# A change to a kernel

A Trainium2 kernel in Tile for eight cores. Each change is traced through the code before it is run; then its result is given, and at the end why.

## The inputs

From the reference program:

~~~python
kernel_name = 'mk_decoder_postln_d1_seqx_r2_952c42'
~~~

The reference program's inputs, by name, type and shape, before any split over the cores:

~~~text
x: bfloat16 [16, 512, 512]
ctx_1024: bfloat16 [16, 512, 512]
L0_attn_Wqkv: bfloat16 [1536, 512]
L0_attn_Wout: bfloat16 [512, 512]
L0_attn_Wgate: bfloat16 [512, 512]
L0_attn_bgate: bfloat16 [512]
L0_attn_decay_param: bfloat16 [16]
L0_ffn_w_gate: bfloat16 [1536, 512]
L0_ffn_w_up: bfloat16 [1536, 512]
L0_ffn_w_down: bfloat16 [512, 1536]
~~~

## The kernel

This version passes the check below.

~~~python
import numpy as np
import ml_dtypes
import concourse.bass as bass
import concourse.tile as tile
from concourse import mybir
from concourse.libnrt import (
    TRN2_NUM_CORES_PER_NODE,
    PhysicalAddress,
    get_dma_mask_from_physical,
    logical_to_physical_core_id,
)
BF = mybir.dt.bfloat16
F32 = mybir.dt.float32
I16 = mybir.dt.int16
U16 = mybir.dt.uint16
ALU = mybir.AluOpType
ACT = mybir.ActivationFunctionType
AX = mybir.AxisListType
NODE = TRN2_NUM_CORES_PER_NODE
PIECES = tuple((i, 1) for i in range(8))
GROUPS = [list(range(8))]
QMAX = 32767.0
def input_shard_spec():
    ax = ("core_a", "core_b", "hbm")
    return {
        "x": (ax, None, None),
        "ctx_1024": (ax, None, None),
        "L0_ffn_w_gate": (ax, None),
        "L0_ffn_w_up": (ax, None),
        "L0_ffn_w_down": (None, ax),
    }
def _plan(node):
    phys = [logical_to_physical_core_id(lg, node, trn_type="TRN2") for lg in range(NODE)]
    return {phys[lg]: (lg % 8, phys[lg - lg % 8]) for lg in range(NODE)}
def _consts():
    ident = np.eye(128, dtype=np.float32)
    p = np.arange(128)
    bones = (p[:, None] // 32 == p[None, :] // 32).astype(np.float32)
    lt = np.zeros((128, 4, 128), np.float32)
    for d in range(4):
        e = p[None, :] + 128 * d - p[:, None]
        lt[:, d, :] = np.where(e >= 0, 0.9 ** np.maximum(e, 0), 0.0)
    return np.concatenate([ident, bones, lt.reshape(128, 512)], axis=1)
def kernel(tc, ins, outs):
    nc = tc.nc
    v, s, g, pe, sy = nc.vector, nc.scalar, nc.gpsimd, nc.tensor, nc.sync
    x, ctx = ins["x"], ins["ctx_1024"]
    wqkv, wout, wgate = ins["L0_attn_Wqkv"], ins["L0_attn_Wout"], ins["L0_attn_Wgate"]
    bgate, decp = ins["L0_attn_bgate"], ins["L0_attn_decay_param"]
    fg, fu, fd = ins["L0_ffn_w_gate"], ins["L0_ffn_w_up"], ins["L0_ffn_w_down"]
    out = outs[0]
    cdram = nc.inline_tensor(_consts().astype(ml_dtypes.bfloat16), name="cbf")
    idf = nc.inline_tensor(np.eye(128, dtype=np.float32), name="cf32")
    wd_dram = nc.dram_tensor("wd_bounce", [192, 512], BF)
    gath = nc.dram_tensor("gath", [1024, 4096], BF)
    from contextlib import ExitStack
    es = ExitStack()
    with es:
        cp = es.enter_context(tc.sbuf_pool(name="const", bufs=1))
        ps_ = tc.psum_pool(name="psum", bufs=1)
        ps = ps_.__enter__()
        def mm_ps(name="mm"):
            return ps.tile([128, 512], F32, name=name, tag="mm", bufs=5)
        def tr_ps(shape, dt=BF):
            return ps.tile(shape, dt, name="trp", tag="tr", bufs=2)
        wp_ = tc.sbuf_pool(name="wts", bufs=1, side="right")
        W = wp_.__enter__()
        cb = cp.tile([128, 768], BF, name="cb")
        idn = cp.tile([128, 128], F32, name="idn")
        ones4 = cp.tile([4, 128], F32, name="ones4")
        mhalf = cp.tile([128, 8], F32, name="mhalf")
        x_tok = cp.tile([128, 8, 512], BF, name="x_tok")
        x2 = cp.tile([128, 8, 512], BF, name="x2")
        xq = W.tile([128, 4, 1024], BF, name="xq")
        eg = W.tile([128, 8, 768], BF, name="eg")
        eu = W.tile([128, 8, 768], BF, name="eu")
        ed = cp.tile([128, 6144], BF, name="ed")
        mg = W.tile([128, 768], BF, name="mg")
        mu = W.tile([128, 768], BF, name="mu")
        ap_ = tc.sbuf_pool(name="attn", bufs=1)
        A = ap_.__enter__()
        wq_nat = A.tile([128, 12, 512], BF, name="wq_nat")
        wg_nat = A.tile([128, 4, 512], BF, name="wg_nat")
        wo_nat = A.tile([128, 4, 512], BF, name="wo_nat")
        gu = A.tile([96, 4, 512], BF, name="gu")
        dn = A.tile([128, 4, 192], BF, name="dn")
        bg4 = A.tile([4, 128], BF, name="bg4")
        dc4 = A.tile([4, 4], BF, name="dc4")
        ct = A.tile([128, 8, 512], BF, name="ct")
        xr = x[:, :, :].flatten().rearrange("(t p f) -> p t f", p=128, f=512)
        wqr = wqkv[:, :].rearrange("(m p) f -> p m f", p=128)
        s.dma_start(out=gu[:, 0:2, :], in_=fg[:, :].rearrange("(t p) f -> p t f", p=96))
        sy.dma_start(out=cb[:, 0:128], in_=cdram[:, 0:128])
        s.dma_start(out=dc4[:], in_=decp[:].rearrange("(m p) -> m p", p=4))
        sy.dma_start(out=x_tok[:, 0:4, :], in_=xr[:, 0:4, :])
        sy.dma_start(out=wq_nat[:, 4:8, :], in_=wqr[:, 4:8, :])
        sy.dma_start(out=wq_nat[:, 8:12, :], in_=wqr[:, 8:12, :])
        sy.dma_start(out=wq_nat[:, 0:4, :], in_=wqr[:, 0:4, :])
        sy.dma_start(out=bg4[:], in_=bgate[:].rearrange("(m p) -> m p", p=128))
        sy.dma_start(out=cb[:, 128:768], in_=cdram[:, 128:768])
        sy.dma_start(out=gu[:, 2:4, :], in_=fu[:, :].rearrange("(t p) f -> p t f", p=96))
        sy.dma_start(out=x_tok[:, 4:8, :], in_=xr[:, 4:8, :])
        sy.dma_start(out=wg_nat[:], in_=wgate[:, :].rearrange("(m p) f -> p m f", p=128))
        sy.dma_start(out=ct[:], in_=ctx[:, :, :].flatten().rearrange("(t p f) -> p t f", p=128, f=512))
        sy.dma_start(out=dn[:], in_=fd[:, :].rearrange("(t p) f -> p t f", p=128))
        sy.dma_start(out=wo_nat[:], in_=wout[:, :].rearrange("(m p) f -> p m f", p=128))
        sy.dma_start(out=idn[:], in_=idf[:, :])
        ident, bones, lt = cb[:, 0:128], cb[:, 128:256], cb[:, 256:768]
        s.preload_act_table_set("natural_log_exp_and_others")
        g.memset(ones4[:], 1.0)
        g.memset(mhalf[:], -0.5)
        LN6 = 13.815510557964274
        tiny = A.tile([128, 2], F32, name="tiny")
        g.memset(tiny[:, 0:1], 1e-30)
        g.memset(tiny[:, 1:2], LN6)
        onr = A.tile([1, 512], BF, name="onr")
        g.memset(onr[:], 1.0)
        c2t = ct
        for t in range(8):
            g.tensor_tensor(c2t[:, t, :], ct[:, t, :], ct[:, t, :], ALU.mult)
        xT = [A.tile([128, 4, 512], BF, name=f"xT{b}") for b in range(2)]
        wqT = A.tile([128, 12, 4, 128], BF, name="wqT")
        wgT = A.tile([128, 4, 4, 128], BF, name="wgT")
        woT = A.tile([128, 4, 4, 128], BF, name="woT")
        cols = A.tile([128, 4], F32, name="cols")
        dec = A.tile([128, 4], F32, name="dec")
        outT = [A.tile([128, 4, 512], BF, name=f"outT{b}") for b in range(2)]
        vT = [A.tile([128, 4, 512], BF, name=f"vT{b}") for b in range(2)]
        o2 = vT
        def cpy(eng, dst, src):
            if eng is s:
                s.copy(dst, src)
            else:
                v.tensor_copy(dst, src)
        def transpose_group(dst, srcs, eng):
            w = srcs[0].shape[0]
            pt = tr_ps([128, len(srcs) * w])
            for i, a in enumerate(srcs):
                pe.transpose(pt[:, i * w : (i + 1) * w], a, ident[0 : a.shape[0], 0 : a.shape[0]])
            cpy(eng, dst, pt[:])
        def do_xT(b, c2, eng):
            srcs = [x_tok[:, 4 * b + t, (2 * c2 + c) * 128 : (2 * c2 + c + 1) * 128] for c in range(2) for t in range(4)]
            transpose_group(xT[b][:, 2 * c2 : 2 * c2 + 2, :].rearrange("p a b -> p (a b)"), srcs, eng)
        def do_wT(dst, nat, m2, eng):
            srcs = [nat[:, m, c * 128 : (c + 1) * 128] for m in (2 * m2, 2 * m2 + 1) for c in range(4)]
            transpose_group(dst[:, 2 * m2 : 2 * m2 + 2].rearrange("p a b c -> p (a b c)"), srcs, eng)
        def do_wo(c2, eng):
            srcs = [wo_nat[:, o, (2 * c2 + c) * 128 : (2 * c2 + c + 1) * 128] for c in range(2) for o in range(4)]
            transpose_group(woT[:, 2 * c2 : 2 * c2 + 2].rearrange("p a b c -> p (a b c)"), srcs, eng)
        def do_cols():
            dcb = A.tile([4, 128], BF, name="dcb")
            g.tensor_copy(dcb[:].rearrange("p (a b) -> p a b", b=32), dc4[:].unsqueeze(2).to_broadcast([4, 4, 32]))
            pcol = tr_ps([128, 4])
            pe.transpose(pcol[:], dcb[:], ident[0:4, 0:4])
            s.activation(dec[:], pcol[:], ACT.Exp, scale=-1.0)
            v.tensor_scalar(dec[:], dec[:], 1.0, None, ALU.add)
            v.reciprocal(dec[:], dec[:])
            v.tensor_scalar(dec[:], dec[:], 1e-8, None, ALU.max)
        def do_bg():
            pcol = tr_ps([128, 4])
            pe.transpose(pcol[:], bg4[:], ident[0:4, 0:4])
            v.tensor_copy(cols[:], pcol[:])
        def quant(src, P, n, dst):
            nb = n // 32
            mx = A.tile([P, nb], F32, name=f"mx{P}", bufs=2)
            rc = A.tile([P, nb], F32, name=f"rc{P}", bufs=2)
            wi = A.tile([P, n], I16, name=f"wi{P}", bufs=2)
            b3 = src.rearrange("p (a b) -> p a b", b=32)
            v.tensor_reduce(mx[:], b3, AX.X, ALU.max, apply_absolute_value=True)
            v.tensor_scalar(mx[:], mx[:], 1.0 / 7.0, 1e-12, ALU.mult, ALU.max)
            v.reciprocal(rc[:], mx[:])
            w3 = wi[:].rearrange("p (a b) -> p a b", b=32)
            v.tensor_tensor(w3, b3, rc[:].unsqueeze(2).to_broadcast([P, nb, 32]), ALU.mult)
            v.tensor_tensor(dst.rearrange("p (a b) -> p a b", b=32), w3, mx[:].unsqueeze(2).to_broadcast([P, nb, 32]), ALU.mult)
        guq = A.tile([96, 4, 512], BF, name="guq")
        dnq = A.tile([128, 768], BF, name="dnq")
        wdT = A.tile([96, 2, 512], BF, name="wdT")
        def do_gu(wsel, mine):
            pt = tr_ps([128, 4, 192])
            for c in range(4):
                for t in range(2):
                    pe.transpose(pt[:, c, t * 96 : (t + 1) * 96], guq[:, 2 * wsel + t, c * 128 : (c + 1) * 128], ident[0:96, 0:96])
            v.tensor_copy(
                mine[:].rearrange("p (i c k) -> p c i k", c=4, k=12),
                pt[:].rearrange("p c (i k) -> p c i k", k=12),
            )
        def do_dn():
            pt = tr_ps([96, 2, 512])
            for t in range(2):
                for h in range(4):
                    pe.transpose(pt[:, t, h * 128 : (h + 1) * 128], dnq[:, h * 192 + t * 96 : h * 192 + (t + 1) * 96], ident)
            v.tensor_copy(wdT[:], pt[:])
            sy.dma_start(out=wd_dram[:, :].rearrange("(t p) f -> p t f", p=96), in_=wdT[:])
        def proj(b, m):
            p_ = mm_ps()
            for c in range(4):
                pe.matmul(p_[:], wqT[:, m, c, :], xT[b][:, c, :], start=(c == 0), stop=(c == 3))
            return p_
        def phi(p_, nm):
            e = A.tile([128, 512], BF, name="e", bufs=3)
            r = A.tile([128, 512], BF, name="r", bufs=3)
            o = A.tile([128, 512], BF, name=nm, bufs=3)
            s.activation(e[:], p_[:], ACT.Exp)
            s.activation(r[:], p_[:], ACT.Relu)
            v.tensor_scalar(e[:], e[:], 1.0, None, ALU.min)
            v.tensor_tensor(o[:], e[:], r[:], ALU.add)
            return o
        def att_a(b, j, mid_pe=None):
            kT = phi(proj(b, 4 + j), "kT")
            pv = proj(b, 8 + j)
            s.copy(vT[b][:, j, :], pv[:])
            if mid_pe:
                mid_pe()
            qT = phi(proj(b, j), "qT")
            kv = A.tile([128, 512], BF, name="kv", bufs=2)
            rkv = A.tile([128, 512], BF, name="rkv", bufs=2)
            rks = A.tile([128, 512], BF, name="rks", bufs=2)
            qk = A.tile([128, 512], BF, name="qk", bufs=2)
            qr = A.tile([128, 512], BF, name="qr", bufs=3)
            db = dec[:, j : j + 1].to_broadcast([128, 512])
            v.tensor_tensor_scan(rks[:], db, kT[:], 0.0, ALU.mult, ALU.add)
            v.tensor_tensor(qk[:], qT[:], rks[:], ALU.mult)
            v.tensor_tensor(kv[:], kT[:], vT[b][:, j, :], ALU.mult)
            v.tensor_tensor_scan(rkv[:], db, kv[:], 0.0, ALU.mult, ALU.add)
            v.tensor_tensor(qr[:], qT[:], rkv[:], ALU.mult)
            return qk, qr
        def att_b(b, j, qk, qr):
            pd = ps.tile([128, 512], F32, name="pd", tag="pd", bufs=1)
            pe.matmul(pd[:], bones, qk[:], start=True, stop=True)
            ld = A.tile([128, 512], F32, name="ld", bufs=2)
            rd = A.tile([128, 512], BF, name="rd", bufs=2)
            s.activation(ld[:], pd[:], ACT.Ln, bias=tiny[:, 0:1])
            s.activation(rd[:], ld[:], ACT.Exp, scale=-1.0)
            v.tensor_scalar(rd[:], rd[:], 1e6, None, ALU.min)
            v.tensor_tensor(outT[b][:, j, :], rd[:], qr[:], ALU.mult)
        def gate(b, m):
            pg = mm_ps()
            for c in range(4):
                pe.matmul(pg[:], wgT[:, m, c, :], outT[b][:, c, :], start=(c == 0), stop=(c == 3))
            gt = A.tile([128, 512], BF, name="gt", bufs=3)
            s.activation(gt[:], pg[:], ACT.Sigmoid, bias=cols[:, m : m + 1])
            d = A.tile([128, 512], BF, name="d", bufs=2)
            v.tensor_tensor(d[:], outT[b][:, m, :], vT[b][:, m, :], ALU.subtract)
            v.tensor_tensor(d[:], d[:], gt[:], ALU.mult)
            v.tensor_tensor(o2[b][:, m, :], d[:], vT[b][:, m, :], ALU.add)
        def q_gu(t):
            quant(gu[:, t, :], 96, 512, guq[:, t, :])
        r1 = wq_nat
        def do_r1(T):
            t = T % 4
            pr = mm_ps()
            for d_ in range(t + 1):
                pe.matmul(pr[:], lt[:, d_ * 128 : (d_ + 1) * 128], c2t[:, T - d_, :], start=(d_ == 0), stop=(d_ == t))
            s.activation(r1[:, T, :], pr[:], ACT.Identity, bias=1.0)
        with tc.manual_schedule(engines={mybir.EngineType.Activation, mybir.EngineType.PE}):
            do_xT(0, 0, v)
            do_xT(0, 1, s)
            do_cols()
            do_wT(wqT, wq_nat, 2, v)
            q_gu(0)
            do_wT(wqT, wq_nat, 4, s)
            q_gu(1)
            extra = {
                0: lambda: (do_wT(wqT, wq_nat, 3, v), do_wT(wqT, wq_nat, 5, s), do_wT(wqT, wq_nat, 1, v)),
                1: lambda: (do_xT(1, 0, s), do_xT(1, 1, v)),
                2: lambda: (do_bg(), do_wT(wgT, wg_nat, 0, s), do_r1(0), do_r1(1)),
                3: lambda: (do_wT(wgT, wg_nat, 1, s), do_r1(2), do_r1(3)),
                4: lambda: (do_wo(0, s), do_gu(0, mg), do_r1(4)),
                5: lambda: (do_wo(1, s), do_gu(1, mu), do_r1(5)),
                6: lambda: (do_dn(), do_r1(6), do_r1(7)),
            }
            pend = None
            for n in range(8):
                b, j = n // 4, n % 4
                if n == 0:
                    st_ = att_a(b, j, lambda: do_wT(wqT, wq_nat, 0, v))
                else:
                    st_ = att_a(b, j)
                if n in (1, 2):
                    q_gu(n + 1)
                if n == 4:
                    quant(dn[:].rearrange("p a b -> p (a b)"), 128, 768, dnq[:])
                if pend is not None:
                    att_b(*pend)
                if n in extra:
                    extra[n]()
                pend = (b, j) + st_
            gate_order = [(b, m) for b in range(2) for m in range(4)]
            att_b(*pend)
            s.preload_act_table_set("sigmoid_and_others")
            for b, m in gate_order:
                gate(b, m)
        with tc.collective(replica_groups=GROUPS, shared_outs=[eg[:], eu[:], ed[:]], sems=3) as cc:
            cc.remote_dma_broadcast_einops(eg[:], mg[:], remote_sem=cc.sems[0], repeat="R p f -> S p R f")
            cc.remote_dma_broadcast_einops(eu[:], mu[:], remote_sem=cc.sems[1], repeat="R p f -> S p R f")
            cc.remote_dma_broadcast_einops(
                ed[:], wd_dram[:, :].rearrange("(i k) f -> i (k f)", k=12), remote_sem=cc.sems[2], repeat="R i f -> S (R i) f"
            )
            cc.wait_inc(cc.sems[0], 16, acquire=[eg[:]])
            cc.wait_inc(cc.sems[1], 16, acquire=[eu[:]])
            cc.wait_inc(cc.sems[2], 16, acquire=[ed[:]])
        xm = cp.tile([128, 512], I16, name="xm")
        am2 = cp.tile([128, 2], F32, name="am2")
        RS = 512.0 ** -0.5
        for T in range(8):
            b, t = T // 4, T % 4
            py = mm_ps()
            for c in range(4):
                pe.matmul(py[:], o2[b][:, c, t * 128 : (t + 1) * 128], woT[:, c].rearrange("p a b -> p (a b)"), start=(c == 0), stop=False)
            pe.matmul(py[:], ident, x_tok[:, T, :], start=False, stop=True)
            def sm(nm, w=1):
                return A.tile([128, w], F32, name=nm, bufs=4)
            hs, hq, nm, nv, ee, rs, nb = [sm(n_) for n_ in ("hs", "hq", "nm", "nv", "ee", "rs", "nb")]
            junk = A.tile([128, 512], BF, name="junk", bufs=2)
            s.activation(junk[:], py[:], ACT.Copy, accum_out=hs[:])
            s.activation(junk[:], py[:], ACT.Square, scale=RS, accum_out=hq[:])
            v.tensor_scalar(nm[:], hs[:], -1.0 / 512.0, None, ALU.mult)
            v.scalar_tensor_tensor(nv[:], nm[:], nm[:], hq[:], ALU.mult, ALU.subtract)
            v.tensor_scalar(ee[:], nv[:], -1e-5, 1e-10, ALU.mult, ALU.add)
            y = A.tile([128, 512], F32, name="y", bufs=3)
            v.scalar_tensor_tensor(y[:], py[:], nm[:], r1[:, T, :], ALU.add, ALU.mult)
            st2, mv2 = sm("st2", 6), sm("mv2", 2)
            v.bn_stats(st2[:], y[:])
            v.bn_aggr(mv2[:], st2[:])
            v.tensor_tensor(ee[:], ee[:], mv2[:, 1:2], ALU.add)
            g.tensor_tensor(rs[:], ee[:], mhalf[:, 0:1], ALU.pow)
            v.scalar_tensor_tensor(nb[:], mv2[:, 0:1], -1.0, rs[:], ALU.mult, ALU.mult)
            s.activation(x2[:, T, :], y[:], ACT.Identity, bias=nb[:], scale=rs[:])
            if T == 7:
                v.tensor_reduce(am2[:, 0:1], xm[:].bitcast(BF), AX.X, ALU.max)
                v.tensor_reduce(am2[:, 1:2], x2[:, T, :], AX.X, ALU.max, apply_absolute_value=True)
            elif T == 0:
                v.tensor_scalar(xm[:], x2[:, T, :].bitcast(I16), 0x7FFF, None, ALU.bitwise_and)
            else:
                xa = A.tile([128, 512], I16, name="xa", bufs=2)
                v.tensor_scalar(xa[:], x2[:, T, :].bitcast(I16), 0x7FFF, None, ALU.bitwise_and)
                v.tensor_tensor(xm[:].bitcast(BF), xm[:].bitcast(BF), xa[:].bitcast(BF), ALU.max)
            if t % 2 == 1:
                pt = tr_ps([128, 4, 256])
                for c in range(4):
                    for t_ in range(2):
                        pe.transpose(pt[:, c, t_ * 128 : (t_ + 1) * 128], x2[:, T - 1 + t_, c * 128 : (c + 1) * 128], ident)
                cpy(v if T == 7 else s, xq[:, :, (T - 1) * 128 : (T + 1) * 128], pt[:])
        ap_.__exit__(None, None, None)
        ps_.__exit__(None, None, None)
        F = es.enter_context(tc.sbuf_pool(name="ffn", bufs=1))
        G = F.tile([128, 8, 12, 128], BF, name="G")
        U = F.tile([128, 8, 12, 128], BF, name="U")
        ps = es.enter_context(tc.psum_pool(name="psum2", bufs=1))
        def gmax(stat, n, nm, warm=None):
            dep, n1, n2 = warm or (None, 0, 0)
            with ExitStack() as ms:
                if warm:
                    ms.enter_context(tc.manual_schedule(engines={mybir.EngineType.PE}))
                    wps = ps.tile([128, 512], F32, name="wps", tag="mm2", bufs=3)
                pt = ps.tile([n, 128], F32, name="gm", tag="sm", bufs=2)
                pe.transpose(pt[:], stat, idn[:])
                for _ in range(n1):
                    pe.matmul(wps[:], ident, dep, start=True, stop=True)
                lm = cp.tile([n, 1], F32, name=f"lm{nm}")
                v.tensor_reduce(lm[:], pt[:], AX.X, ALU.max)
                al = cp.tile([n, 8], F32, name=f"al{nm}")
                with tc.collective(replica_groups=GROUPS, shared_outs=[al[:]], sems=1) as cc:
                    inc = cc.remote_dma_broadcast_einops(al[:], lm[:], remote_sem=cc.sems[0], repeat="R p f -> S p (R f)")
                    cc.wait_inc(cc.sems[0], inc, acquire=[al[:]])
                gm = cp.tile([n, 1], F32, name=f"gq{nm}")
                v.tensor_reduce(gm[:], al[:], AX.X, ALU.max)
                dg = cp.tile([n, n], F32, name=f"dg{nm}")
                v.tensor_scalar(dg[:], idn[0:n, 0:n], gm[:], None, ALU.mult)
                pb = ps.tile([128, n], F32, name="gb", tag="sm", bufs=2)
                pe.matmul(pb[:], ones4[0:n, :], dg[:], start=True, stop=True)
                for _ in range(n2):
                    pe.matmul(wps[:], ident, dep, start=True, stop=True)
            return pb
        wrm = cp.tile([128, 2], F32, name="wrm")
        def warm_act(func, dep):
            s.activation(wrm[:, 0:1], dep, func)
        def scl(nm):
            return cp.tile([128, 1], F32, name=nm)
        mx2 = gmax(am2[:], 2, "x", (x2[:, 7, :], 4, 5))
        warm_act(ACT.Silu, am2[:, 0:1])
        sx, rx, t0 = scl("sx"), scl("rx"), scl("t0")
        v.tensor_reduce(t0[:], mx2[:], AX.X, ALU.max)
        v.tensor_scalar(sx[:], t0[:], 1.0 / QMAX, 1e-12, ALU.mult, ALU.max)
        v.reciprocal(rx[:], sx[:])
        fp1_ = tc.sbuf_pool(name="ffn1", bufs=1)
        F1 = fp1_.__enter__()
        for b in range(2):
            for c2 in range(2):
                xi = F1.tile([128, 2, 512], I16, name="xi", tag="sp", bufs=2)
                sl = xq[:, 2 * c2 : 2 * c2 + 2, b * 512 : (b + 1) * 512]
                v.tensor_scalar(xi[:], sl, rx[:], None, ALU.mult)
                v.tensor_copy(sl, xi[:])
        def ffn_mm(w, k):
            p_ = ps.tile([128, 8, 128], F32, name="mm2", tag="mm2", bufs=3)
            for b in range(2):
                for c in range(4):
                    lhs = w[:].rearrange("p R f -> p (R f)")[:, c * 12 + k :: 48]
                    pe.matmul(p_[:, 4 * b : 4 * b + 4].rearrange("p a b -> p (a b)"), lhs, xq[:, c, b * 512 : (b + 1) * 512], start=(c == 0), stop=(c == 3))
            return p_
        R = F1.tile([128, 4, 8, 256], BF, name="R")
        s4 = cp.tile([128, 4], F32, name="s4")
        def rmax(dst, src, src2=None):
            v.tensor_tensor(dst, dst if src2 is None else src2, src, ALU.max)
        def fold(h, widths):
            for w in widths:
                for i in (2 * h, 2 * h + 1):
                    q = R[:, i].rearrange("p a b -> p (a b)")
                    v.tensor_tensor(q[:, 0:w], q[:, 0:w], q[:, w : 2 * w], ALU.max)
            if widths[-1] == 128:
                for i in (2 * h, 2 * h + 1):
                    q = R[:, i].rearrange("p a b -> p (a b)")
                    v.tensor_reduce(s4[:, i : i + 1], q[:, 0:128], AX.X, ALU.max)
        def pair(X, kp):
            return X[:, :, 2 * kp : 2 * kp + 2, :].rearrange("p t k f -> p t (k f)")
        def absmask(dst, src):
            v.tensor_scalar(dst.bitcast(I16), src.bitcast(I16), 0x7FFF, None, ALU.bitwise_and)
        Fs = {}
        def gate_part(kp):
            Ga = R[:, 0] if kp == 0 else F1.tile([128, 8, 256], BF, name="Ga", bufs=2)[:]
            Fa = F1.tile([128, 8, 256], BF, name="Fa", bufs=6)[:]
            for i in range(2):
                p_ = ffn_mm(eg, 2 * kp + i)
                s.copy(G[:, :, 2 * kp + i, :], p_[:])
                if kp == 0:
                    h_ = slice(i * 128, (i + 1) * 128)
                    absmask(Ga[:, :, h_], G[:, :, i, :])
                    s.activation(Fa[:, :, h_], G[:, :, i, :], ACT.Silu, scale=sx[:])
                    absmask(Fa[:, :, h_], Fa[:, :, h_])
            if kp:
                s.activation(Fa, pair(G, kp), ACT.Silu, scale=sx[:])
                absmask(Ga, pair(G, kp))
                rmax(R[:, 0], Ga)
                absmask(Fa, Fa)
            if kp == 1:
                rmax(R[:, 1], Fa, Fs[0])
            elif kp:
                rmax(R[:, 1], Fa)
            Fs[kp] = Fa
        def up_part(kp):
            Fa = Fs[kp]
            if kp < 5:
                Ua = R[:, 2] if kp == 0 else F1.tile([128, 8, 256], BF, name="Ua", tag="Ga", bufs=2)[:]
                for i in range(2):
                    p_ = ffn_mm(eu, 2 * kp + i)
                    s.copy(U[:, :, 2 * kp + i, :], p_[:])
                    if kp < 5:
                        s.activation(Ua[:, :, i * 128 : (i + 1) * 128], p_[:], ACT.Abs)
                if kp == 0:
                    v.tensor_tensor(R[:, 3], Fa, Ua, ALU.mult)
                else:
                    Pa = F1.tile([128, 8, 256], BF, name="Pa", tag="sp", bufs=2)
                    v.tensor_tensor(Pa[:], Fa, Ua, ALU.mult)
                    rmax(R[:, 2], Ua)
                    rmax(R[:, 3], Pa[:])
                if kp == 4:
                    fold(1, (1024,))
            else:
                for i in range(2):
                    p_ = ffn_mm(eu, 2 * kp + i)
                    s.copy(U[:, :, 2 * kp + i, :], p_[:])
                    Ua = F1.tile([128, 8, 128], BF, name="Ua1", tag="Ga", bufs=2)
                    absmask(Ua[:], U[:, :, 2 * kp + i, :])
                    Pa = F1.tile([128, 8, 128], BF, name="Pa1", tag="sp", bufs=2)
                    v.tensor_tensor(Pa[:], Fa[:, :, i * 128 : (i + 1) * 128], Ua[:], ALU.mult)
                    q = R[:, 2:4].rearrange("p i a b -> p i (a b)")
                    rmax(q[:, 0, 0:1024], Ua[:].rearrange("p a b -> p (a b)"))
                    rmax(q[:, 1, 0:1024], Pa[:].rearrange("p a b -> p (a b)"))
                fold(1, (512, 256, 128))
        def row(nm, n=2):
            return cp.tile([128, n], F32, name=nm)
        for kp in range(6):
            gate_part(kp)
        fold(0, (1024, 512, 256, 128))
        m2 = gmax(s4[:, 0:2], 2, "g")
        ta, sca, rca = row("ta"), row("sca"), row("rca")
        rg, kf = scl("rg"), scl("kf")
        v.tensor_scalar(ta[:], m2[:], 1.0 / QMAX, None, ALU.mult)
        v.tensor_scalar(ta[:, 0:1], ta[:, 0:1], sx[:], None, ALU.mult)
        v.tensor_scalar(sca[:], ta[:], 1e-12, None, ALU.max)
        v.reciprocal(rca[:], sca[:])
        sgc, sfc = sca[:, 0:1], sca[:, 1:2]
        v.tensor_scalar(rg[:], rca[:, 0:1], sx[:], None, ALU.mult)
        v.tensor_scalar(kf[:], rca[:, 1:2], sgc, 1.0 / 65536.0, ALU.mult, ALU.mult)
        def chain_a(T):
            v.tensor_scalar(G[:, T].bitcast(I16), G[:, T], rg[:], None, ALU.mult)
        Bs = {}
        def chain_b(T):
            S_ = F.tile([128, 12, 128], F32, name="S_", bufs=2)
            B_ = F.tile([128, 12, 128], U16, name="B_", bufs=6)
            s.activation(S_[:], G[:, T].bitcast(I16), ACT.Sigmoid, scale=sgc)
            s.activation(B_[:], S_[:], ACT.Copy, scale=65536.0)
            Bs[T] = B_
        def chain_c(T):
            gi = G[:, T].bitcast(I16)
            v.tensor_tensor(G[:, T], gi, Bs[T][:], ALU.mult)
            v.tensor_scalar(gi, G[:, T], kf[:], None, ALU.mult)
        for kp in range(4):
            up_part(kp)
        warm_act(ACT.Sigmoid, sca[:, 0:1])
        chain_a(0)
        up_part(4)
        chain_a(1)
        up_part(5)
        chain_b(0)
        chain_b(1)
        for T in range(2, 6):
            chain_a(T)
            chain_b(T)
        mb = gmax(s4[:, 2:4], 2, "u", (R[:, 2, 0:2, :].rearrange("p a b -> p (a b)"), 4, 10))
        tb, scb, rcb = row("tb"), row("scb"), row("rcb")
        ru, ko = scl("ru"), scl("ko")
        v.tensor_scalar(tb[:], mb[:], sx[:], 1.0 / QMAX, ALU.mult, ALU.mult)
        v.tensor_scalar(scb[:], tb[:], 1e-12, None, ALU.max)
        v.reciprocal(rcb[:], scb[:])
        rso = rcb[:, 1:2]
        v.tensor_scalar(ru[:], rcb[:, 0:1], sx[:], None, ALU.mult)
        v.tensor_scalar(ko[:], rso, sfc, scb[:, 0:1], ALU.mult, ALU.mult)
        dhi = cp.tile([128, 128], BF, name="dhi")
        dlo = cp.tile([128, 128], BF, name="dlo")
        rhi = cp.tile([128, 1], BF, name="rhi")
        rlo = cp.tile([128, 1], F32, name="rlo")
        ep3 = cp.tile([128, 1], F32, name="ep3")
        def diag():
            v.tensor_copy(rhi[:], rso)
            v.tensor_tensor(rlo[:], rso, rhi[:], ALU.subtract)
            v.tensor_scalar(dhi[:], ident, rso, None, ALU.mult)
            v.tensor_scalar(dlo[:], ident, rlo[:], None, ALU.mult)
            v.tensor_scalar(ep3[:], rso, rso, 1e-5, ALU.mult, ALU.mult)
        for T in range(4):
            chain_c(T)
        fp1_.__exit__(None, None, None)
        wp_.__exit__(None, None, None)
        recv_pool = es.enter_context(tc.sbuf_pool(name="recv", bufs=1, side="right"))
        recv = [recv_pool.tile([128, 7, n_, 512], BF, name=f"recv{i}") for i, (_, n_) in enumerate(PIECES)]
        O = x_tok
        gcc = es.enter_context(tc.collective(replica_groups=GROUPS, shared_outs=[r_[:] for r_ in recv], sems=len(PIECES) + 1))
        plans = [_plan(0), _plan(1)]
        of = out[:, :, :].flatten().rearrange("(r t p f) -> r p t f", r=8, p=128, f=512)
        def gather(i):
            t0, n = PIECES[i]
            sem = gcc.sems[i]
            for arm in tc.SwitchCoreId([mybir.EngineType.Pool, mybir.EngineType.SP], n=2 * NODE):
                plan = plans[arm.node_id_4 & 1]
                me = arm.pa.phys
                rank, root = plan[me]
                if rank:
                    pa = PhysicalAddress.from_phys(root)
                    gcc.remote_dma(
                        recv[i][:, rank - 1, :, :].rearrange("p a b -> p (a b)"),
                        O[:, t0 : t0 + n, :].rearrange("p a b -> p (a b)"),
                        remote_sem=sem,
                        pid=pa.pnc,
                        routing_id=pa.rid,
                        dma_engine_mask=get_dma_mask_from_physical(me, root),
                    )
                else:
                    inc = sum(
                        bin(get_dma_mask_from_physical(p_, root)).count("1")
                        for p_, (r_, root_) in plan.items()
                        if root_ == root and r_
                    )
                    sy.dma_start(out=of[0][:, t0 : t0 + n, :], in_=O[:, t0 : t0 + n, :])
                    gcc.wait_inc(sem, inc, acquire=[recv[i][:]])
                    for t in range(t0, t0 + n):
                        sy.dma_start(
                            out=of[1:8][:, :, t, :].rearrange("r p f -> p r f"),
                            in_=recv[i][:, :, t - t0, :],
                        )
        def down(T, ob):
            p_ = ps.tile([128, 512], F32, name="dn", tag="mm2", bufs=3)
            late = T == 0 or T >= 4
            if not late:
                pe.matmul(p_[:], dhi[:], x2[:, T, :], start=True, stop=False)
                pe.matmul(p_[:], dlo[:], x2[:, T, :], start=False, stop=False)
            for k in range(12):
                pe.matmul(p_[:], ob[:, k, :], ed[:, k * 512 : (k + 1) * 512], start=(late and k == 0), stop=(k == 11))
            if late:
                y = F.tile([128, 512], F32, name="y3", bufs=2)
                v.scalar_tensor_tensor(y[:], p_[:], scb[:, 1:2], x2[:, T, :], ALU.mult, ALU.add)
                p_ = y
            st = F.tile([128, 6], F32, name="st3", bufs=4)
            mv = F.tile([128, 2], F32, name="mv3", bufs=4)
            v.bn_stats(st[:], p_[:])
            v.bn_aggr(mv[:], st[:])
            ee = F.tile([128, 1], F32, name="ee3", bufs=4)
            if late:
                v.tensor_scalar(ee[:], mv[:, 1:2], 1e-5, None, ALU.add)
            else:
                v.tensor_tensor(ee[:], mv[:, 1:2], ep3[:], ALU.add)
            rs = F.tile([128, 1], F32, name="rs3", bufs=4)
            g.tensor_tensor(rs[:], ee[:], mhalf[:, 0:1], ALU.pow)
            nb = F.tile([128, 1], F32, name="nb3", bufs=4)
            v.scalar_tensor_tensor(nb[:], mv[:, 0:1], -1.0, rs[:], ALU.mult, ALU.mult)
            s.activation(O[:, T, :], p_[:], ACT.Identity, bias=nb[:], scale=rs[:])
            for i, (t0, n) in enumerate(PIECES):
                if t0 + n - 1 == T:
                    gather(i)
        def tail(T, ui_eng, oi_eng, ob_eng):
            C_ = U[:, T].bitcast(I16)
            if ui_eng is s:
                s.activation(C_, U[:, T], ACT.Copy, scale=ru[:])
            else:
                v.tensor_scalar(C_, U[:, T], ru[:], None, ALU.mult)
            v.tensor_tensor(U[:, T], G[:, T].bitcast(I16), C_, ALU.mult)
            if oi_eng is s:
                s.activation(C_, U[:, T], ACT.Copy, scale=ko[:])
            else:
                v.tensor_scalar(C_, U[:, T], ko[:], None, ALU.mult)
            cpy(ob_eng, U[:, T], C_)
        for T in range(8):
            tail(T, v if T in (0, 1, 2, 7) else s, v, v if T in (0, 7) else s)
            down(T, U[:, T])
            if T == 0:
                diag()
            if T in (1, 2):
                chain_a(T + 5)
                chain_b(T + 5)
            if T + 4 < 6:
                chain_c(T + 4)
            elif T in (2, 3):
                chain_c(T + 4)
        done = gcc.remote_sem_update_broadcast(gcc.sems[-1]).ins
        gcc.wait_inc(gcc.sems[-1], done.remote_sem_inc(), acquire=[r_[:] for r_ in recv], block_collective=True)
~~~

## The check

Each version is built for the chip and then run in the instruction-level simulator with its race detector on. The run must end, and the outputs must be finite and agree with the reference within bounds. A version can fail by a data race, a semaphore race, a deadlock, NaN or inf, wrong values, a read of memory that it has not written, or a refusal by the build. The simulator fills memory that was never written with NaN and refuses most reads of bytes that still belong to an earlier tile. Tile gives a tile its slot at its first write; tiles of one tag take their slots in the order in which the code first writes them, while other ready work may be reordered; a deadlock over slots is found when the kernel is built.

## Change 1, to the kernel above

~~~diff
--- before.py
+++ after.py
@@ -160,7 +160,7 @@
             pcol = tr_ps([128, 4])
             pe.transpose(pcol[:], bg4[:], ident[0:4, 0:4])
             v.tensor_copy(cols[:], pcol[:])
-        def quant(src, P, n, dst):
+        def quant(src, P, n, dst, eng=None):
             nb = n // 32
             mx = A.tile([P, nb], F32, name=f"mx{P}", bufs=2)
             rc = A.tile([P, nb], F32, name=f"rc{P}", bufs=2)
@@ -171,7 +171,7 @@
             v.reciprocal(rc[:], mx[:])
             w3 = wi[:].rearrange("p (a b) -> p a b", b=32)
             v.tensor_tensor(w3, b3, rc[:].unsqueeze(2).to_broadcast([P, nb, 32]), ALU.mult)
-            v.tensor_tensor(dst.rearrange("p (a b) -> p a b", b=32), w3, mx[:].unsqueeze(2).to_broadcast([P, nb, 32]), ALU.mult)
+            (eng or v).tensor_tensor(dst.rearrange("p (a b) -> p a b", b=32), w3, mx[:].unsqueeze(2).to_broadcast([P, nb, 32]), ALU.mult)
         guq = A.tile([96, 4, 512], BF, name="guq")
         dnq = A.tile([128, 768], BF, name="dnq")
         wdT = A.tile([96, 2, 512], BF, name="wdT")
@@ -233,10 +233,13 @@
             s.activation(rd[:], ld[:], ACT.Exp, scale=-1.0)
             v.tensor_scalar(rd[:], rd[:], 1e6, None, ALU.min)
             v.tensor_tensor(outT[b][:, j, :], rd[:], qr[:], ALU.mult)
-        def gate(b, m):
+        def gate_mm(b, m):
             pg = mm_ps()
             for c in range(4):
                 pe.matmul(pg[:], wgT[:, m, c, :], outT[b][:, c, :], start=(c == 0), stop=(c == 3))
+            return pg
+        def gate(b, m, pg=None):
+            pg = pg or gate_mm(b, m)
             gt = A.tile([128, 512], BF, name="gt", bufs=3)
             s.activation(gt[:], pg[:], ACT.Sigmoid, bias=cols[:, m : m + 1])
             d = A.tile([128, 512], BF, name="d", bufs=2)
@@ -244,7 +247,7 @@
             v.tensor_tensor(d[:], d[:], gt[:], ALU.mult)
             v.tensor_tensor(o2[b][:, m, :], d[:], vT[b][:, m, :], ALU.add)
         def q_gu(t):
-            quant(gu[:, t, :], 96, 512, guq[:, t, :])
+            quant(gu[:, t, :], 96, 512, guq[:, t, :], g if t > 1 else v)
         r1 = wq_nat
         def do_r1(T):
             t = T % 4
@@ -279,17 +282,19 @@
                 if n in (1, 2):
                     q_gu(n + 1)
                 if n == 4:
-                    quant(dn[:].rearrange("p a b -> p (a b)"), 128, 768, dnq[:])
+                    quant(dn[:].rearrange("p a b -> p (a b)"), 128, 768, dnq[:], g)
                 if pend is not None:
                     att_b(*pend)
                 if n in extra:
                     extra[n]()
                 pend = (b, j) + st_
-            gate_order = [(b, m) for b in range(2) for m in range(4)]
+            pgs = [gate_mm(0, m) for m in range(4)]
             att_b(*pend)
             s.preload_act_table_set("sigmoid_and_others")
-            for b, m in gate_order:
-                gate(b, m)
+            for m in range(4):
+                gate(0, m, pgs[m])
+            for m in range(4):
+                gate(1, m)
         with tc.collective(replica_groups=GROUPS, shared_outs=[eg[:], eu[:], ed[:]], sems=3) as cc:
             cc.remote_dma_broadcast_einops(eg[:], mg[:], remote_sem=cc.sems[0], repeat="R p f -> S p R f")
             cc.remote_dma_broadcast_einops(eu[:], mu[:], remote_sem=cc.sems[1], repeat="R p f -> S p R f")
@@ -475,6 +480,8 @@
         m2 = gmax(s4[:, 0:2], 2, "g")
         ta, sca, rca = row("ta"), row("sca"), row("rca")
         rg, kf = scl("rg"), scl("kf")
+        sxq = scl("sxq")
+        v.tensor_scalar(sxq[:], sx[:], 1.0 / QMAX, None, ALU.mult)
         v.tensor_scalar(ta[:], m2[:], 1.0 / QMAX, None, ALU.mult)
         v.tensor_scalar(ta[:, 0:1], ta[:, 0:1], sx[:], None, ALU.mult)
         v.tensor_scalar(sca[:], ta[:], 1e-12, None, ALU.max)
@@ -508,10 +515,9 @@
             chain_a(T)
             chain_b(T)
         mb = gmax(s4[:, 2:4], 2, "u", (R[:, 2, 0:2, :].rearrange("p a b -> p (a b)"), 4, 10))
-        tb, scb, rcb = row("tb"), row("scb"), row("rcb")
+        scb, rcb = row("scb"), row("rcb")
         ru, ko = scl("ru"), scl("ko")
-        v.tensor_scalar(tb[:], mb[:], sx[:], 1.0 / QMAX, ALU.mult, ALU.mult)
-        v.tensor_scalar(scb[:], tb[:], 1e-12, None, ALU.max)
+        v.tensor_scalar(scb[:], mb[:], sxq[:], 1e-12, ALU.mult, ALU.max)
         v.reciprocal(rcb[:], scb[:])
         rso = rcb[:, 1:2]
         v.tensor_scalar(ru[:], rcb[:, 0:1], sx[:], None, ALU.mult)
@@ -569,7 +575,7 @@
                         )
         def down(T, ob):
             p_ = ps.tile([128, 512], F32, name="dn", tag="mm2", bufs=3)
-            late = T == 0 or T >= 4
+            late = T >= 4
             if not late:
                 pe.matmul(p_[:], dhi[:], x2[:, T, :], start=True, stop=False)
                 pe.matmul(p_[:], dlo[:], x2[:, T, :], start=False, stop=False)
@@ -613,12 +619,12 @@
             down(T, U[:, T])
             if T == 0:
                 diag()
-            if T in (1, 2):
-                chain_a(T + 5)
-                chain_b(T + 5)
-            if T + 4 < 6:
+            if T in (2, 3):
+                chain_a(T + 4)
+                chain_b(T + 4)
+            if T in (0, 1):
                 chain_c(T + 4)
-            elif T in (2, 3):
-                chain_c(T + 4)
+            elif T in (3, 4):
+                chain_c(T + 3)
         done = gcc.remote_sem_update_broadcast(gcc.sems[-1]).ins
         gcc.wait_inc(gcc.sems[-1], done.remote_sem_inc(), acquire=[r_[:] for r_ in recv], block_collective=True)
~~~

### Trace

1. The hunks, in the diff's order:
 - `quant` gains `eng=None`; its last multiply goes to `(eng or v)`. Buffers touched: `wi`, `mx`, `dst`.
 - `gate` is split into `gate_mm` (tag "mm", four matmuls) and the remainder, which takes `pg`.
 - `q_gu` passes `g` for t > 1; the `dn` quant passes `g`.
 - Four `gate_mm(0, m)` calls now stand before the last `att_b(*pend)`; the gates follow it.
 - A new `sxq` [128,1] holds `sx / QMAX`.
 - `tb` goes; `scb` is formed from `mb` and `sxq` in one instruction.
 - In `down`, `late` loses `T == 0`.
 - `chain_a`/`chain_b` for 6 and 7 move to T = 2, 3; `chain_c` for 6 and 7 moves to T = 3, 4.

2. Quantiser on GpSimd. The instruction reads `w3` (I16, SBUF), the broadcast of `mx` (F32, SBUF) and writes `guq[:, t, :]` or `dnq` (BF, SBUF). The Trainium skill's PSUM page bars GpSimd from PSUM; is any operand there? `mx`, `wi`, `guq` and `dnq` all come from pool `A`, which is `tc.sbuf_pool`. None is in PSUM. Shapes are [96,16,32] and [128,24,32] on both sides.

3. Reuse behind that engine move. `wi96`, `mx96` have `bufs=2`; q_gu(2) and q_gu(3) take the slots of q_gu(0) and q_gu(1). Tile's tracked accesses release a slot only after its GpSimd reader too. `do_gu(1, mu)` at n = 5 reads `guq[:, 2:4]`, written by `g` in trips 1 and 2; `do_dn` at n = 6 reads `dnq`, written in trip 4. Each write stands earlier in the code, and its dependency is tracked across engines.

4. PSUM slots of the hoisted gates. Tag "mm" has `bufs=5`. Trip n = 7 takes three slots for its projections, each read by `phi` or `s.copy(vT...)` before the loop ends. Then `pgs` takes four tiles and holds them. Does anything between need more than the one slot left? `att_b(*pend)` uses tag "pd", not "mm". Next, `gate(0, 0, pgs[0])` reads the first held tile through the Sigmoid; `gate(1, 0)` takes the fifth slot, and `gate(1, 1)` takes the slot of `pgs[0]`, whose reader comes earlier in Activation's fixed order. No cycle over slots arises.

5. Data of the hoisted gates. `gate_mm(0, m)` reads `outT[0][:, c, :]` for c = 0..3. The pending call runs one trip late: `att_b(0, 3)` runs in trip n = 4. So all four columns are written before the loop ends. `wgT` comes from `do_wT(wgT, wg_nat, 0, s)` in trip 2 and the index 1 call in trip 3. `gate(1, m)` runs after the last `att_b`, which writes `outT[1][:, 3, :]`. `o2 = vT` is overwritten in place at column m only, and the matmuls do not read `vT`.

6. Scale arithmetic. Before: (mb · sx · 1/QMAX) max 1e-12. After: (mb · `sxq`) max 1e-12, with `sxq` = sx/QMAX. The same value up to rounding. `sxq` is written by `v.tensor_scalar(sxq[:], sx[:], ...)` right after the first `gmax(..., "g")`, ahead of its read; `mb` is the only PSUM tensor input. Is `tb` read elsewhere? Its two lines are both replaced, and `rcb`, `ru`, `ko` read `scb`/`rcb` only.

7. The moved chains. Trip 0: `chain_c(4)`; trip 1: `chain_c(5)`; trip 2: `chain_a(6)`, `chain_b(6)`; trip 3: `chain_a(7)`, `chain_b(7)`, then `chain_c(6)`; trip 4: `chain_c(7)`. `tail(4)` needs `G[:, 4]` from trip 0, `tail(5)` from trip 1, `tail(6)` from trip 3, `tail(7)` from trip 4: all earlier. `B_` has `bufs=6`; tiles 0..5 fill them, and tile 6 takes the slot of `Bs[0]`, read by `chain_c(0)` before the loop. No use precedes its producer here.

8. The `late` hunk. With `late = T >= 4`, T = 0 is not late. `down(0, ...)` therefore issues `pe.matmul(p_[:], dhi[:], x2[:, T, :], start=True, stop=False)` and the `dlo` matmul. Who writes `dhi` and `dlo`? Only `diag()`, through `v.tensor_scalar(dhi[:], ident, rso, ...)` and the `dlo` line. Where is `diag()` called? The loop body reads `tail(...)`, `down(T, U[:, T])`, then `if T == 0:` `diag()`. The call stands after `down(0)` in the code, and the hunk that edits this loop leaves those lines as context.

9. Could another line fill them first? `dhi = cp.tile([128, 128], BF, name="dhi")` merely declares; no memset touches it. Could Tile move `diag()` ahead of the matmul? Dependencies are taken in the code's order: the read comes first, so the later write is ordered behind it as a write after a read, not before it. The old `late` avoided this: T = 0 took the `y3` path with `scb`, and T = 1..3 came after `diag()`.

10. The same trip reads `ep3`: `v.tensor_tensor(ee[:], mv[:, 1:2], ep3[:], ALU.add)` runs in `down(0)`, and `ep3` is also written solely in `diag()`. So three tiles, `dhi`, `dlo` and `ep3`, are read before any first write, when none of them has even a slot. If bytes were read, they would be NaN or another tile's, and those of `dhi` and `dlo` would enter the accumulation in `p_` and then `O[:, 0, :]`.

11. Weighing. The quantiser move, hoisted gates, folded scale and moved chains all close. The read of `dhi` at T = 0 is certain on every schedule, since code order alone decides it. Its nature is a read of memory never written, met at the first matmul of `down(0)`. NaN in the output would be a consequence behind it; a refusal while building is possible in form, but the cause would be the same unwritten read. The forecast is failure by a read of unwritten memory.

Verdict before the run: it reads memory that it has not written, or goes out of bounds (chance of passing: 3 in 100).

### Result

The version read memory that it had not written, or went out of bounds.

~~~text
concourse.bass_interp.WorkerFailure: Worker process crashed during simulation: 1 (exit code 1), 2 (exit code 1), 3 (exit code 1), 4 (exit code 1), 5 (exit code 1), 6 (exit code 1), 7 (exit code 1), 8 (exit code 1)
Worker 1 raised RuntimeError: Attempt to read data for sbuf tensor dhi_1718 (id: 343) accessed memory that's uninitialized
(The other workers' errors are in this exception's `raised`, and on stderr.)
~~~

## Trying a fix

Step 8 found it: worker 1's `dhi_1718` (id 343) is the `dhi` that `down(0)` reads before `diag()`, since the change set `late = T >= 4`. Calling `diag()` first also supplies `dlo` and `ep3` and keeps T = 0 on the matmul path; the cut message names neither.

~~~diff
--- before.py
+++ after.py
@@ -617,7 +617,7 @@
         for T in range(8):
             tail(T, v if T in (0, 1, 2, 7) else s, v, v if T in (0, 7) else s)
-            down(T, U[:, T])
             if T == 0:
                 diag()
+            down(T, U[:, T])
             if T in (2, 3):
                 chain_a(T + 4)
~~~

`diag()` reads only `rso` and `ident`, both written before the loop, so `dhi`, `dlo` and `ep3` exist when `down(0)` reads them. No tile is added and no slot count changes. T = 0 then uses the arithmetic that T = 1 to 3 already used. The remaining risk is a second fault in the GpSimd quantiser or the moved chains, which the first read may have hidden; both traced clean. Chance of passing: 91 in 100.

The patched version was refused by the build.

~~~text
(TensorTensor: I-365)Source Kernel "test_kernel:timed_kernel"File "kernel.py",line 174 [INTERNAL_ERROR] [NCC_IBIR766] Instruction I-365 (TensorTensor) cannot run on engine Pool: the Pool engine does not support a mixed int/float TensorTensor (in0=int16, in1=float32). This is an instruction-specific engine requirement. Please check if the opcode is allowed to run on this engine with this exact instruction configuration. - Please open a support ticket at https:/issues/new. You may also be able to obtain more information using the 'XLA_IR_DEBUG' and 'XLA_HLO_DEBUG' environment variables.
~~~

### A second try, on top of the first

The first try stopped at the build, before any simulation, so the `dhi` cure stands untested. The refusal is a second fault of change 1 that the earlier run did not report. Line 174 is the last multiply of `quant`: `w3` views `wi`, which is I16, and `mx` is F32, the message's int16 and float32. The change sent it to Pool for `q_gu(2)`, `q_gu(3)` and the `dn` quant. The other `g.tensor_tensor` calls take two BF or two F32 inputs. The repair has to give Pool a float first input while keeping the I16 rounding. Each block is scaled by 7 over its maximum, so `w3` holds -7 to 7, exact in BF. `v.tensor_copy` can therefore cast into `dst`, which the multiply then overwrites in place. A new tile would add bytes to pool `attn`; returning the multiply to `v` would undo the move.

~~~diff
--- before.py
+++ after.py
@@ -172,5 +172,9 @@
             w3 = wi[:].rearrange("p (a b) -> p a b", b=32)
             v.tensor_tensor(w3, b3, rc[:].unsqueeze(2).to_broadcast([P, nb, 32]), ALU.mult)
-            (eng or v).tensor_tensor(dst.rearrange("p (a b) -> p a b", b=32), w3, mx[:].unsqueeze(2).to_broadcast([P, nb, 32]), ALU.mult)
+            d3 = dst.rearrange("p (a b) -> p a b", b=32)
+            if eng is g:
+                v.tensor_copy(d3, w3)
+                w3 = d3
+            (eng or v).tensor_tensor(d3, w3, mx[:].unsqueeze(2).to_broadcast([P, nb, 32]), ALU.mult)
         guq = A.tile([96, 4, 512], BF, name="guq")
         dnq = A.tile([128, 768], BF, name="dnq")
~~~

Pool now multiplies BF by F32, so the named mix is gone, and the product is rounded to BF as before. The cast has the form of the printed `v.tensor_copy(sl, xi[:])`. No tile or byte is added, and Tile orders cast, multiply and transposes on `guq` and `dnq`. The risks are a build rule against two float widths on Pool, and a fault that the simulator meets only later. Chance of passing: 86 in 100.

The patched version passed the check.

The run confirms both patches together; the version patched only for `diag()` never reached a reported pass, and the patched version was not run on a chip. They cure both faults. The second patch adds one Vector cast to each of three quants; the multiplies stay on GpSimd. `diag()` could also stand just before the loop. "`diag()` reads only `rso` and `ident`" is false: it also reads `rhi` and `rlo`, which it writes itself. The second try's "before any simulation" is not supported: change 1 held the same mixed multiply, and its run reported an error of the simulator. So a refusal by the build does not show that no simulation had run.

## Why change 1 failed

The deciding rule of the first fault comes from the code and the message: Tile keeps the traced order of a read and a later write of one tile. Before the change, `T == 0` in `late` sent that trip through `y3` and `scb`, and trips 1 to 3 came after `diag()`.

The second rule comes from the build, as its message puts it for this multiply: Pool does not support a `tensor_tensor` that mixes an integer and a float input, here int16 and float32. Before the change that multiply ran on the Vector engine.

A chip would be harmed by the first fault too (not run): the matmul would take whatever bytes lie there as its stationary operand and, with `start=True`, begin the sum in `p_` with that product, which reaches output tile 0.

The trace in hindsight. The forecast was right about the first failure. Steps 8 and 9 decided it, and the run settled step 11's doubt between a refusal at build and a read at run. Step 10's `ep3` and `dlo` are true in the code, but that run stopped before showing them.

Step 2 lists the I16 and F32 inputs yet tests only for PSUM and shape. Step 11's claim that the quantiser move closes is therefore wrong: the next run was refused over that pair. Step 6's "`rcb`, `ru`, `ko` read `scb`/`rcb` only" is false as well: `ru` also reads `sx`, and `ko` also reads `sfc`. None of them reads `tb`, so the removal of `tb` is still sound. The patched version passes with the four held "mm" tiles of five, the six `B_` slots and the moved chains left as they were.

To carry over. When a condition that kept one loop trip off a path is narrowed, list every tile the newly taken path reads and check that the bytes read are written earlier in code order than the first trip that takes the path reads them. When an instruction moves to another engine, check its input dtypes against that engine as well as its memories and shapes.
